# A change to a kernel

A Trainium2 kernel in raw Bass. Each change is traced through the code before it is run; then its result is given, and at the end why.

## The inputs

From the reference program:

~~~python
kernel_name = 'mk_adj_preln_d2_adj_r2_1968fb'
_drawn_inputs = setup_inputs
def setup_inputs(seed: int=0):
    np.random.seed(seed)
    _w = jnp.asarray
    def _rec_inputs():
        import jax
        import jax.numpy as jnp
        _gk = jax.random.key(seed)
        x = -0.0005207 + 1.001 * jax.random.normal(jax.random.fold_in(_gk, 1), (8192, 128), jnp.float32)
        _a = jax.random.bernoulli(jax.random.fold_in(_gk, 2), 0.000976562, (8192, 8192))
        adj = _a.astype(jnp.int32)
        return (x, adj)
    x, adj = _rec_inputs()
    def _L0_gnn_setup():
        import jax, jax.numpy as jnp
        import numpy as np
        N, D = (4096, 128)
        NEG_BIG = -9000000000000000.0
        key = jax.random.key(seed)
        k1, k2, k3 = jax.random.split(key, 3)
        h = jax.random.normal(k1, (N, D), dtype=jnp.float32)
        adj = jax.random.randint(k2, (N, N), 0, 2, dtype=jnp.int32)
        bound = np.sqrt(6.0 / (2 * D + 1)).astype(np.float32)
        a = jax.random.uniform(k3, (2 * D, 1), dtype=jnp.float32, minval=-bound, maxval=bound)
        return {'h': h, 'adj': adj, 'a': a}
    _L0_gnn_all = _L0_gnn_setup()
    _L0_gnn_in = {k: v for k, v in _L0_gnn_all.items() if k in ('a',)}
    del _L0_gnn_all
    def _L1_gnn_setup():
        import jax, jax.numpy as jnp
        import numpy as np
        N = 4096
        IN_F = 128
        OUT_F = 128
        key = jax.random.key(seed)
        k_v, k_adj, k1, k2, k3, kb = jax.random.split(key, 6)
        stdv = 1.0 / np.sqrt(OUT_F)
        V = jax.random.normal(k_v, (N, IN_F), dtype=jnp.float32)
        adj = jax.random.randint(k_adj, (N, N), 0, 4, dtype=jnp.int32)
        w1 = jax.random.uniform(k1, (IN_F, OUT_F), jnp.float32, -stdv, stdv)
        w2 = jax.random.uniform(k2, (IN_F, OUT_F), jnp.float32, -stdv, stdv)
        w3 = jax.random.uniform(k3, (IN_F, OUT_F), jnp.float32, -stdv, stdv)
        bias = jax.random.uniform(kb, (OUT_F,), jnp.float32, -stdv, stdv)
        return {'V': V, 'adj': adj, 'w1': w1, 'w2': w2, 'w3': w3, 'bias': bias}
    _L1_gnn_all = _L1_gnn_setup()
    _L1_gnn_in = {k: v for k, v in _L1_gnn_all.items() if k in ('w1', 'w2', 'w3', 'bias')}
    del _L1_gnn_all
    return {'x': x, 'adj': adj, 'L0_gnn_a': _L0_gnn_in['a'], 'L1_gnn_w1': _L1_gnn_in['w1'], 'L1_gnn_w2': _L1_gnn_in['w2'], 'L1_gnn_w3': _L1_gnn_in['w3'], 'L1_gnn_bias': _L1_gnn_in['bias']}
def setup_inputs(seed=0):
    import zlib
    import numpy as np
    out = dict(_drawn_inputs(seed))
    spreads = {}
    factors = {}
    for name, (base, spread) in spreads.items():
        noise = np.random.default_rng([zlib.crc32(name.encode()), seed]).standard_normal(out[name].shape)
        drawn = base * np.exp(spread * noise) if base else spread * noise
        out[name] = jnp.asarray(drawn.astype(out[name].dtype))
    for name, factor in factors.items():
        out[name] = (out[name] * factor).astype(out[name].dtype)
    return out
~~~

## The kernel

This version passes the check below. Parts that the changes do not touch are left out, as marked.

~~~python
import itertools
from contextlib import ExitStack
import concourse.bass as bass
from concourse import mybir
P = 128
N = 8192
D = 128
NT = N // P
WB = 1024
NB = N // WB
TB = WB // P
GT = 4
NG = NT // GT
GW = GT * WB
NPAIR = NT // 2
MP = NB * NG // 2
D1 = D + 1
CH = 4
NCH = NT // CH
LC = 8
H = NB // 2
KC = LC // CH
NLC = NT // LC
# ... lines 24 to 45 stand in the diff
F32 = mybir.dt.float32
F16 = mybir.dt.float16
BF16 = mybir.dt.bfloat16
F8 = mybir.dt.float8e4
U8 = mybir.dt.uint8
I32 = mybir.dt.int32
ALU = mybir.AluOpType
ACT = mybir.ActivationFunctionType
AX = mybir.AxisListType.X
def unit_order(i):
# ... lines 56 to 63 stand in the diff
    return [next(early) if pos in at else next(late) for pos in range(UB)]
UNITS = [(i, pos, p) for i in range(NB) for pos, p in enumerate(unit_order(i))]
AT = {(i, p): n for n, (i, pos, p) in enumerate(UNITS)}
def direct(n):
# ... lines 68 to 84 stand in the diff
    def __enter__(self):
        self.ctx.__enter__()
# ... lines 87 to 89 left out
    def sb(self, name, shape, dt=F32):
        return self.ctx.enter_context(self.nc.sbuf_tensor(f"{self.name}_{name}", shape, dt))
    def ps(self, name, shape, dt=F32):
        return self.ctx.enter_context(self.nc.psum_tensor(f"{self.name}_{name}", shape, dt))
    def sem(self, name):
        return self.ctx.enter_context(self.nc.semaphore(f"{self.name}_{name}"))
    def pool_dma_sem(self, name):
        return self.nc.alloc_semaphore(f"{self.name}_{name}")
def constants(nc, ph):
    ident = ph.sb("ident", [P, P])
    ones = ph.sb("ones", [P, P])
    cleared, made, filled = ph.sem("cleared"), ph.sem("made"), ph.sem("filled")
# ... lines 102 to 114 left out
def normalise(nc, ph, block, src, h, on_pe, act_step, dve_step, dve_first=None, src_out=None, sp_last=None,
# ... lines 116 to 120 left out
    counted, averaged, biased, rooted, inverted, shifted, normed = (
        ph.sem(n) for n in ("counted", "averaged", "biased", "rooted", "inverted", "shifted", "normed"))
    tiles = src.rearrange("(t p) d -> p t d", p=P)
    def span(c):
        return slice(c * LC, (c + 1) * LC)
# ... lines 126 to 134 left out
    def _(act):
        for c in range(NLC + 2):
# ... lines 137 to 139 left out
            if 1 <= c <= NLC:
                act.wait_ge(shifted, c)
                for t in range((c - 1) * LC, c * LC):
                    nc.scalar.activation(h[:, t, 0:D], h[:, t, 0:D], ACT.Relu, bias=shift[:, t:t + 1],
                                         scale=rstd[:, t:t + 1]).then_inc(normed, 1)
# ... lines 145 to 176 left out
def scores_phase(nc, name, ident, ones, x, a2, h, h1c, h2c, mean_h, h1b=None):
    with Phase(nc, name) as ph:
# ... lines 179 to 181 left out
        total = ph.sb("total", [P, LC, D])
# ... lines 183 to 188 left out
        a_wide, turned, hT_ready, projected, spread, taken, copied, averaged_h, totalled = (
# ... lines 190 to 192 left out
        with nc.Block() as block:
# ... lines 194 to 225 left out
            def act_step(act, k):
# ... lines 227 to 267 left out
def general_maxima(nc, ident, ones, adjG, h1c, h2c, mb):
    with Phase(nc, "mx") as ph:
        adj = ph.sb("adj", [P, 2, WB], I32)
        off = ph.sb("off", [P, 2, WB])
        best = ph.sb("best", [P, WB])
        top = ph.sb("top", [P, NT])
# ... lines 274 to 278 left out
        adj_in = [ph.sem(f"adj_in{b}") for b in range(2)]
        adj_used = [ph.sem(f"adj_used{b}") for b in range(2)]
        best_set, turned, topped, m_ready = (
            ph.sem(n) for n in ("best_set", "turned", "topped", "m_ready"))
# ... lines 283 to 354 left out
        adj = ph.sb("adj", [P, 2, WB], I32)
# ... lines 356 to 364 left out
        part = ph.sb("part", [P, TB, D])
        mh = ph.sb("mh", [P, TB, D])
        xin = ph.sb("xin", [P, TB, D])
        adj_in = [ph.sem(f"adj_in{b}") for b in range(2)]
# ... lines 369 to 373 left out
        z_ready, e_ready, drained, fin, x_in, x_out = (
            ph.sem(n) for n in ("z_ready", "e_ready", "drained", "fin", "x_in", "x_out"))
        FIN = 7
        xt = x.rearrange("(i t p) d -> i p t d", p=P, t=TB)
        x1t = x1.rearrange("(i t p) d -> i p t d", p=P, t=TB)
# ... lines 379 to 473 left out
def values_phase(nc, ident, x1, ws, h, vw):
    K = len(ws)
    with Phase(nc, "va") as ph:
# ... lines 477 to 480 left out
        w_in = ph.pool_dma_sem("w_in")
        turned, hT_ready, projected, taken = (
            ph.sem(n) for n in ("turned", "hT_ready", "projected", "taken"))
        with nc.Block() as block:
# ... lines 485 to 504 left out
            def act_step(act, k):
# ... lines 506 to 523 left out
def general_kinds(nc, adjG, vw, x1, bias, out):
    K = 3
    with Phase(nc, "ki") as ph:
        adj = ph.sb("adj", [P, 2, WB], I32)
# ... lines 528 to 530 left out
        xin = ph.sb("xin", [P, TB, D])
        brow = ph.sb("brow", [P, D])
        adj_in = [ph.sem(f"adj_in{b}") for b in range(2)]
        m_ready = [ph.sem(f"m_ready{b}") for b in range(2)]
        m_used = [ph.sem(f"m_used{b}") for b in range(2)]
        b_in, fin, x_in, x_out = (ph.sem(n) for n in ("b_in", "fin", "x_in", "x_out"))
        FIN = 2
        x1t = x1.rearrange("(i t p) d -> i p t d", p=P, t=TB)
# ... lines 539 to 619 left out
CHUNKS = [(k, c) for k in range(H) for c in range(2)]
# ... lines 621 to 623 left out
USED_TO = [sum(1 for e in range(f % SLOTS, f + 1, SLOTS) if LOADS[e][1] < NG - 1) for f in range(len(LOADS))]
LEAD = 5
def pairs_of(factors):
    return factors[:, :].rearrange("p (t k d) -> p t k d", t=NT, k=2)
def fast_layers(nc, ident, x, adjG, a2, a_rows, w1, bias, a8d, rise_row, part_row, x1, out, bad):
    FIN, WEIGH, NCK = 2 * TB, 5, len(CHUNKS)
    NDIRECT = DIRECT_TO[NU - 1]
    with Phase(nc, "fp") as ph:
        spread_ok = ph.sb("spread_ok", [P, 1])
        mean_h = ph.sb("mean_h", [P, D])
# ... lines 634 to 641 stand in the diff
        h = values[:, :].rearrange("p (t d) -> p t d", d=D1)
        vw = values[:, 0:NT * D].bitcast(F16).rearrange("p (t k d) -> p t k d", k=2, d=D)
        xin, tmp = ph.sb("xin", [P, TB, D]), ph.sb("tmp", [P, TB, D])
        part = ph.sb("part", [D, 2, 512])
        alone, den, inv = (ph.sb(n, [P, TB]) for n in ("alone", "den", "inv"))
        hT = ph.sb("hT", [D, 2, CH * P])
        seen = ph.sb("seen", [P, WB], I32)
# ... lines 649 to 651 left out
        ends, top = ph.sb("ends", [P, 2]), ph.sb("top", [P, 2])
        big, power, inverse, scale, unscale = (
# ... lines 654 to 659 left out
        nh2, z, srise, off, src, srcs = (
            ph.sb(n, [P, NT]) for n in ("nh2", "z", "srise", "off", "src", "srcs"))
# ... lines 662 to 668 left out
        def slots(name, n):
# ... lines 670 to 678 stand in the diff
        turned, hT_ready, projected, upper, lower = named("turned", "hT_ready", "projected", "upper", "lower")
        ended, topped, scaled, scaled0 = named("ended", "topped", "scaled", "scaled0")
        go, act_step, dve_step, pe_step, sp_step, pool_step = named(
            "go", "act_step", "dve_step", "pe_step", "sp_step", "pool_step")
        made, loaded = ph.sem("made"), slots("loaded", NLC)
        counted0, averaged0, biased0, rooted0, inverted0, shifted0, normed0 = named(
            "counted0", "averaged0", "biased0", "rooted0", "inverted0", "shifted0", "normed0")
        multiplied, dotted, turned0, hT_ready0, scored, taken, wide_one, totalled, meant, mean_out = named(
            "multiplied", "dotted", "turned0", "hT_ready0", "scored", "taken", "wide_one", "totalled", "meant", "mean_out")
        ended0, crossed, spread, topped0, bounded, exped, paired, risen, rise_out, rowed, rowed_out, warmed = named(
            "ended0", "crossed", "spread", "topped0", "bounded", "exped", "paired", "risen", "rise_out", "rowed",
            "rowed_out", "warmed")
        weighted, headed, tailed = named("weighted", "headed", "tailed")
        a_in, across_in = ph.pool_dma_sem("a_in"), ph.pool_dma_sem("across_in")
# ... lines 693 to 700 stand in the diff
        ot = out.rearrange("(s c t p) d -> s p c t d", p=P, t=4, s=2)
        ef = pairs_of(factors)
        tiles = x.rearrange("(t p) d -> p t d", p=P)
        across = rise[:, 1, 0:2 * D].rearrange("p (k d) -> p k d", k=2)
        product = tmp[:, :, :].rearrange("p (k t) d -> p k t d", k=2)
        total = part[:, :, :].rearrange("p k w -> p (k w)").rearrange("p (t d) -> p t d", d=D)
        flat = rise_row.rearrange("t p -> (t p)")
# ... lines 708 to 718 stand in the diff
            return bank[:, 3 * (i % 2) + k, :]
        def near(half):
            return bank[:, 6 + half, :]
        def span(c):
            return slice(c * LC, (c + 1) * LC)
        def chunk(c):
            return bank[:, PAIRS[c // 2][c % 2], :]
        with nc.Block() as block:
            @block.sync
# ... lines 728 to 746 stand in the diff
                        before = LOADS[f - SLOTS]
                        if before[1] == NG - 1:
                            sp.wait_ge(moved, len(CHUNKS) * (2 - before[0]))
# ... lines 750 to 782 stand in the diff
                    if i == 1:
                        act.wait_ge(b_in, 16)
                    else:
                        act.wait_ge(part_kept, 16 * (i - 1))
                    act.sem_inc(act_step, 1)
                    for half in range(2):
                        nc.scalar.activation(part[:, half, :], near(half), ACT.Identity, bias=bcol[:, 0:1],
                                             scale=unscale[:, 0:1]).then_inc(part_out, 1)
                def root(i):
                    act.wait_ge(biased, i + 1)
                    nc.scalar.activation(std[:, :], var[:, :], ACT.Sqrt).then_inc(rooted, 1)
                def norm(i):
                    act.wait_ge(shifted, i + 1)
                    if i:
                        act.wait_ge(turned, i * 2)
                    act.sem_inc(act_step, 1)
                    for t in range(TB):
                        nc.scalar.activation(tmp[:, t, :], xin[:, t, :], ACT.Relu, bias=shift[:, t:t + 1],
                                             scale=rstd[:, t:t + 1]).then_inc(normed, 1)
                def copy(i):
                    if i:
                        act.wait_ge(projected, i * 2)
                    for k in range(2):
                        act.wait_ge(turned, i * 2 + k + 1)
# ... lines 807 to 824 stand in the diff
                        nc.scalar.activation(std0[:, span(c)], var0[:, span(c)], ACT.Sqrt).then_inc(rooted0, 1)
                    if c == NLC - 1:
                        nc.scalar.activation(warm[:, :], std0[:, 0:1], ACT.Exp, scale=0.0).then_inc(warmed, 1)
                    if 1 <= c <= NLC:
                        act.wait_ge(shifted0, c)
                        for t in range((c - 1) * LC, c * LC):
                            nc.scalar.activation(h[:, t, 0:D], h[:, t, 0:D], ACT.Relu, bias=shift0[:, t:t + 1],
                                                 scale=rstd0[:, t:t + 1]).then_inc(normed0, 1)
                    if c >= 2:
                        for k in range((c - 2) * KC, (c - 1) * KC):
                            if k in BY_PE:
                                m = BY_PE.index(k)
                                act.wait_ge(turned0, m + 1)
# ... lines 838 to 871 stand in the diff
                heads(NB - 1)
                for r in range(2):
                    for c in range(NCK):
                        act.wait_ge(summed, r * NCK + c + 1)
                        act.dma_start(ot[1 - r][:, c], rows[:, c, :, :]).then_inc(stored, 16)
# ... lines 877 to 888 stand in the diff
                nc.gpsimd.affine_select(out=ident[:, :], in_=ident[:, :], compare_op=ALU.not_equal, fill=1.0,
                                        base=0, pattern=[[-1, P]], channel_multiplier=1).then_inc(made, 1)
                nc.gpsimd.memset(both_ones[:, :], 1.0).then_inc(wide_one, 1)
                nc.gpsimd.memset(nth[:, :], 1.0 / N).then_inc(wide_one, 1)
# ... lines 893 to 899 stand in the diff
                    if c == 0:
                        nc.gpsimd.tensor_copy(total[:, :, :], now).then_inc(totalled, 1)
# ... lines 902 to 942 stand in the diff
                        pool.wait_ge(masks_used, NU)
                    else:
                        pool.wait_ge(stored, 16 * NCK)
                    pool.sem_inc(pool_step, 1)
                    pool.dma_start(rows[:, :, :, :], x1h[s]).then_inc(rows_in, 16)
                    if s:
# ... lines 949 to 956 stand in the diff
                                   part_row[H * s + first:H * s + H].rearrange("i d k w -> d i k w")
                                   ).then_inc(part_in, 16)
                pool.wait_ge(judged, 4)
                nc.gpsimd.partition_all_reduce(worst[:, :], nok[:, :], P, bass.bass_isa.ReduceOp.max
                                               ).then_inc(reduced, 1)
            @block.vector
# ... lines 963 to 969 stand in the diff
                        dve.wait_ge(rise_in, 16 * i)
                    dve.sem_inc(dve_step, 1)
                    for jj in range(2):
                        j = 2 * p + jj
                        nc.vector.scalar_tensor_tensor(
                            out=both[:, n % MASKS, jj, :, :].rearrange("p w k -> p (w k)").bitcast(F32),
                            in0=rise[:, i % 2, :], scalar=ranks[:, 1, j:j + 1],
                            in1=a8[:, n % KEPT, jj * WB:(jj + 1) * WB].bitcast(U8),
                            op0=ALU.max, op1=ALU.mult).then_inc(masks_ready, 1)
                def check(n):
                    if DIRECT_TO[n] > 1:
                        dve.wait_ge(checked, DIRECT_TO[n] - 1)
                    nc.vector.scalar_tensor_tensor(
                        out=seen[:, 0:UNIT // 4], in0=a8[:, n % KEPT, :].bitcast(I32), scalar=OTHER_BITS,
                        in1=seen[:, 0:UNIT // 4], op0=ALU.bitwise_and, op1=ALU.bitwise_or).then_inc(checked, 1)
                def check_again(f):
# ... lines 986 to 988 left out
                    for at, i in enumerate(each):
                        if done + at:
                            dve.wait_ge(summed_up, done + at)
# ... lines 992 to 995 left out
                def finish(i):
                    dve.wait_ge(masks_used, (i + 1) * UB)
# ... lines 998 to 1034 left out
                def tails(i):
                    for k in range(2):
                        dve.wait_ge(upper, i * 2 + k + 1)
                        at = i * TB + k * CH
# ... lines 1039 to 1048 left out
                def weight_scale():
# ... lines 1050 to 1060 left out
                    nc.vector.tensor_scalar(scale[:, :], inverse[:, :], float(D), None, ALU.mult).then_inc(scaled, 1)
                def judge():
# ... lines 1063 to 1065 left out
                    nc.vector.tensor_scalar(clean[:, :], spread_ok[:, :], -1.0, 1.0, ALU.mult,
                                            ALU.add).then_inc(judged, 1)
# ... lines 1068 to 1072 left out
                def take(first, last):
                    m, many = BY_PE.index(first), last - first + 1
                    got = bank[:, 2 + (m == NPE - 1), 2 * CH * m:2 * CH * (m + many)].rearrange("p (t k) -> p k t", k=2)
                    nc.vector.tensor_copy(hc[:, :, first * CH:(last + 1) * CH], got).then_inc(taken, 1)
                def dot(k):
                    at, m = k * CH, BY_DVE.index(k)
                    dve.wait_ge(normed0, at + CH)
# ... lines 1080 to 1082 left out
                    dve.sem_inc(dve_step, 1)
                    nc.vector.tensor_tensor(product, h[:, at:at + CH, 0:D].unsqueeze(1).to_broadcast([P, 2, CH, D]),
                                            across.unsqueeze(2).to_broadcast([P, 2, CH, D]), ALU.mult
# ... lines 1086 to 1094 stand in the diff
                    if c < NLC:
                        dve.wait_ge(loaded[c], 16)
                        for t in range(c * LC, (c + 1) * LC):
                            nc.vector.bn_stats(out=stats0[:, t, :], in_=h[:, t, 0:D]).then_inc(counted0, 1)
                        for t in range(c * LC, (c + 1) * LC):
                            dve.wait_ge(counted0, t + 1)
                            nc.vector.bn_aggr(out=mv0[:, t, :], in_=stats0[:, t, :]).then_inc(averaged0, 1)
                        dve.wait_ge(averaged0, (c + 1) * LC)
                        nc.vector.tensor_scalar(var0[:, span(c)], mv0[:, span(c), 1], EPS, None,
                                                ALU.add).then_inc(biased0, 1)
# ... lines 1105 to 1107 left out
                    if 1 <= c <= NLC:
                        dve.wait_ge(rooted0, c)
                        nc.vector.reciprocal(rstd0[:, span(c - 1)], std0[:, span(c - 1)]).then_inc(inverted0, 1)
# ... lines 1111 to 1140 left out
                nc.vector.tensor_scalar(z[:, :], h1c, top0[:, 0:1], 0.0, ALU.add, ALU.max).then_inc(topped0, 1)
                dve.wait_ge(topped0, 2)
                nc.vector.tensor_scalar(srise[:, :], z[:, :], SPREAD, None, ALU.min).then_inc(bounded, 1)
                nc.vector.tensor_tensor(width[:, :], top0[:, 0:1], top0[:, 1:2], ALU.add).then_inc(topped0, 1)
                dve.wait_ge(exped, 1)
                nc.vector.tensor_scalar(srcs[:, :], src[:, :], SCALE, None, ALU.mult).then_inc(scaled0, 1)
# ... lines 1147 to 1156 left out
                nc.vector.tensor_scalar(ranks[:, :, :].rearrange("p k t -> p (k t)"),
                                        pair[:, :, :, :].rearrange("p k t s -> p (k t s)").bitcast(F32),
                                        1.0 / MARK_BYTE, None, ALU.mult).then_inc(paired, 1)
                dve.wait_ge(topped0, 3)
                nc.vector.tensor_scalar(spread_ok[:, :], width[:, :], SPREAD, None, ALU.is_le).then_inc(topped0, 1)
                value_tails(0)
                dve.wait_ge(risen, 2)
                nc.vector.tensor_copy(rise[:, 0, 512:WB], bank[:, 5, :]).then_inc(rise_out, 1)
                dve.wait_ge(rise_out, 2)
                dve.wait_ge(paired, 5)
# ... lines 1167 to 1176 stand in the diff
                    if i == 0 and pos == 22:
                        dve.wait_ge(meant, 1)
                        nc.vector.tensor_copy(mean_h[:, :], bank[:, 7, 0:D]).then_inc(mean_out, 1)
                        dve.wait_ge(mean_out, 1)
                    if direct(n):
                        check(n)
                    if i == 0 and pos == 26:
                        weight_scale()
                    if i:
                        if pos == MASKS - 1:
# ... lines 1187 to 1194 left out
                dve.wait_ge(checked, NDIRECT)
# ... lines 1196 to 1202 left out
                for s in (1, 0):
# ... lines 1204 to 1210 left out
                    for c in range(NCK + 1):
# ... lines 1212 to 1221 left out
                        if c:
                            dve.wait_ge(flipped, m)
                            nc.vector.tensor_tensor(rows[:, c - 1, :, :],
                                                    chunk(c - 1).rearrange("p (t d) -> p t d", d=D),
                                                    rows[:, c - 1, :, :], ALU.add).then_inc(summed, 1)
# ... lines 1227 to 1230 left out
            def _(pe):
                def weigh(n):
                    i, pos, p = UNITS[n]
                    pe.wait_ge(masks_ready, 2 * (n + 1))
                    if pos == 0 and i >= 2:
                        pe.wait_ge(fin, FIN * (i - 1))
                        pe.wait_ge(lower, 2 * (i - 1))
                    pe.sem_inc(pe_step, 1)
                    for jj in range(2):
                        j = 2 * p + jj
                        for t in range(TB):
                            fresh = pos == 0 and jj == 0 and t % PART == 0
                            hi = both[:, n % MASKS, jj, t * P:(t + 1) * P, 1]
                            lo = both[:, n % MASKS, jj, t * P:(t + 1) * P, 0]
                            nc.tensor.matmul(acc(i, t), hi, ef[:, j, 0, :], start=fresh, stop=False,
                                             skip_group_check=True)
                            nc.tensor.matmul(acc(i, t), hi, ef[:, j, 1, :], start=False, stop=False,
                                             skip_group_check=True)
                            last = nc.tensor.matmul(acc(i, t), lo, ef[:, j, 0, :], start=False, stop=False,
                                                    skip_group_check=True)
                    last.then_inc(masks_used, 1)
# ... lines 1252 to 1258 stand in the diff
                    pe.sem_inc(pe_step, 1)
                    for jj in range(2):
                        j = 2 * p + jj
                        for k in range(2):
                            for half in range(2):
                                at = jj * WB + half * 512
                                last = nc.tensor.matmul(near(half), vw[:, j, k, :], a8[:, n % KEPT, at:at + 512],
                                                        start=(first and jj == 0 and k == 0), stop=False,
                                                        skip_group_check=True)
                    last.then_inc(direct_done, 1)
                def turn(i):
                    for k in range(2):
                        pe.wait_ge(normed, i * TB + (k + 1) * CH)
                        pe.wait_ge(fin, FIN * (i + 1))
# ... lines 1273 to 1317 left out
                for k in range(NPE + 1):
                    if k < NPE:
# ... lines 1320 to 1322 left out
                        pe.sem_inc(pe_step, 1)
# ... lines 1324 to 1327 left out
                    if k >= 1:
                        c = k - 1
                        pe.wait_ge(hT_ready0, c + 1)
                        for t in range(CH):
                            at = 2 * (CH * c + t)
# ... lines 1333 to 1345 left out
                                                   ranks[:, 0, t:t + 1].to_broadcast([P, P]), ident[:, :])
                    last.then_inc(risen, 1)
# ... lines 1348 to 1357 stand in the diff
                        for t in range(2):
                            last = nc.tensor.matmul(bank[:, 7, 0:D], nth[:, :], total[:, t, :], start=(t == 0),
                                                    stop=(t == 1))
                        last.then_inc(meant, 1)
                    if i == 1 and pos == 0:
                        pe.wait_ge(w_in, 16)
                        pe.wait_ge(rowed, 2)
                        pe.wait_ge(mean_out, 1)
                    if i:
                        if pos == 14:
# ... lines 1368 to 1421 left out
def graph_layers(nc, x, adjG, a2, a_rows, w1, w2, w3, bias, out):
    x1 = nc.dram_tensor("x1_scratch", (N, D), F32, kind="Internal").ap()
    a8d = nc.dram_tensor("a8_scratch", (NB * NG, P, GW), U8, kind="Internal").ap()
    rise_row = nc.dram_tensor("rise_scratch", (NT, P), F32, kind="Internal").ap()
    part_row = nc.dram_tensor("part_scratch", (NB, D, 2, 512), F32, kind="Internal").ap()
# ... lines 1427 to 1458 left out
~~~

## The check

Each version is built for the chip and then run in the instruction-level simulator with its race detector on. The run must end, and the outputs must be finite and agree with the reference within bounds. A version can fail by a data race, a semaphore race, a deadlock, NaN or inf, wrong values, a read of memory that it has not written, or a refusal by the build. The simulator fills memory that was never written with NaN and refuses most reads of bytes that still belong to an earlier tile. The race detector takes semaphore waits and drains, with what follows from them, as order. Queue order serves between TensorE's matmuls and transposes, except in the row-tile case below; on another engine it does not order a compute instruction's write after an earlier compute instruction's read, whatever the distance. It also counts as data races, when nothing orders them, two engines on one PSUM bank and 32-partition quadrant, reads included; two matmuls from different row tiles of one tiling mode into one bank and quadrant; and two Pool instructions in which different Q7 cores both read or both write the same 16 partitions, the cores being counted from each operand's start partition. A wait on an engine's compute instruction covers its earlier compute instructions. Most reads of SBUF or PSUM bytes last written under another tensor's name are refused, padding included.

## Change 1, to the kernel above

~~~diff
--- before.py
+++ after.py
@@ -24,22 +24,24 @@
 BY_DVE = (2, 5, 7, 10, 13, 15)
 BY_PE = [k for k in range(NCH) if k not in BY_DVE]
 NPE = len(BY_PE)
+PARTS = [slice(0, 2), slice(2, 4), slice(4, LC)] + [slice(g * LC, (g + 1) * LC) for g in range(1, NLC)]
 PE_RUNS = [(0, 1), (3, 4), (6, 6), (8, 9), (11, 12), (14, 14)]
 EPS = 1e-5
 SLOPE = 0.01
 SPREAD = 8.0
 SCALE = 4096.0
 LIFT = 16.0
-MARK = 2.0
-MARK_BYTE = 64.0
-OTHER_BITS = -0x40404041
+MARK = 2.0 ** -9
+MARK_BYTE = 1.0
+OTHER_BITS = -0x01010102
 TOP_BITS = -(1 << 13)
 UNIT = 2 * WB
 UB = NT // 2
 NU = NB * UB
-RAW = 6
-KEPT = 12
-EARLY = 2
+KEPT = 36
+FLIGHT = 12
+AGAIN_AT = 4
+PART_AT = 28
 MASKS = 3
 PART = 3
 LOW = -3.0e38
@@ -56,8 +58,6 @@
     old = TB // 2 * i
     if i == 1:
         at = [19, 23, 27, 31]
-    elif i == 2:
-        at = [UB - 1 - (old - 1 - k) * 24 // old for k in range(old)]
     else:
         at = [UB - 1 - (old - 1 - k) * UB // old for k in range(old)]
     early, late = iter(range(old)), iter(range(old, UB))
@@ -68,17 +68,7 @@
     i, pos, p = UNITS[n]
     return p < TB // 2 * i
 DIRECT_TO = list(itertools.accumulate(int(direct(n)) for n in range(NU)))
-STORED_TO = [sum(1 for m in range(n % KEPT, n + 1, KEPT) if not direct(m)) for n in range(NU)]
-class Adjacency:
-    def __init__(self, ph, adjG):
-        self.adjG = adjG
-        self.raw = ph.sb("adj", [P, RAW, UNIT], I32)
-        self.adj_in = [ph.sem(f"adj_in{b}") for b in range(RAW)]
-    def load(self, sp, n):
-        i, pos, p = UNITS[n]
-        sp.dma_start(self.raw[:, n % RAW, :],
-                     self.adjG[i * NG + p // 2, :, p % 2 * 2:p % 2 * 2 + 2, :].rearrange("p t w -> p (t w)")
-                     ).then_inc(self.adj_in[n % RAW], 16)
+STORED_TO = [sum(1 for m in range(n % FLIGHT, n + 1, FLIGHT) if not direct(m)) for n in range(NU)]
 class Phase:
     def __init__(self, nc, name):
         self.nc, self.name, self.ctx = nc, name, ExitStack()
@@ -634,8 +624,6 @@
         factors = ph.sb("ef", [P, NT * 2 * D1], F16)
         rise = ph.sb("rise", [P, 2, WB])
         ranks = ph.sb("ranks", [P, 2, NT])
-        edges = Adjacency(ph, adjG)
-        raw, adj_in = edges.raw, edges.adj_in
         a8 = ph.sb("a8", [P, KEPT, UNIT], F8)
         both = ph.sb("both", [P, MASKS, 2, WB, 2], F16)
         values = ph.sb("values", [P, NT * D1])
@@ -670,9 +658,10 @@
             return [ph.sem(f"{name}{b}") for b in range(n)]
         def named(*names):
             return [ph.sem(n) for n in names]
-        a8_out = slots("a8_out", KEPT)
-        kept, masks_ready, masks_used, direct_done, checked = named(
-            "kept", "masks_ready", "masks_used", "direct_done", "checked")
+        a8_out = slots("a8_out", FLIGHT)
+        adj_in = [ph.pool_dma_sem(f"adj_in{b}") for b in range(FLIGHT)]
+        masks_ready, masks_used, direct_done, checked = named(
+            "masks_ready", "masks_used", "direct_done", "checked")
         weighed, fin, part_out, unseen = named("weighed", "fin", "part_out", "unseen")
         counted, averaged, biased, rooted, inverted, shifted, normed = named(
             "counted", "averaged", "biased", "rooted", "inverted", "shifted", "normed")
@@ -693,8 +682,8 @@
         a8_in, used = slots("a8_in", SLOTS), slots("used", SLOTS)
         summed_up, moved, flipped, summed, stored, judged, reduced = named(
             "summed_up", "moved", "flipped", "summed", "stored", "judged", "reduced")
-        x_in, x_out, w_in, b_in, rise_in, rows_in, part_kept, part_in = (
-            ph.pool_dma_sem(n) for n in ("x_in", "x_out", "w_in", "b_in", "rise_in", "rows_in", "part_kept", "part_in"))
+        x_in, x_out, rise_in, part_kept = named("x_in", "x_out", "rise_in", "part_kept")
+        w_in, b_in, rows_in, part_in = (ph.pool_dma_sem(n) for n in ("w_in", "b_in", "rows_in", "part_in"))
         xt = x.rearrange("(i t p) d -> i p t d", p=P, t=TB)
         x1t = x1.rearrange("(i t p) d -> i p t d", p=P, t=TB)
         x1h = x1.rearrange("(s c t p) d -> s p c t d", p=P, t=4, s=2)
@@ -708,11 +697,13 @@
         spare = factors[:, :].bitcast(F32)
         oT = spare[:, 0:NCK * 512].rearrange("p (c w) -> p c w", c=NCK)
         rows = spare[:, NCK * 512:2 * NCK * 512].rearrange("p (c t d) -> p c t d", c=NCK, t=4)
-        partT = a8[:, :, :].rearrange("p b w -> p (b w)").bitcast(F32)[:, 0:NCK * 512].rearrange(
+        partT = a8[:, PART_AT:PART_AT + 8, :].rearrange("p b w -> p (b w)").bitcast(F32).rearrange(
             "p (c w) -> p c w", c=NCK)
-        again = [raw[:, 2 * k:2 * k + 2, :].rearrange("p b w -> p (b w)").bitcast(F8) for k in range(RAW // 2)]
+        again = [a8[:, AGAIN_AT + 8 * k:AGAIN_AT + 8 * k + 8, :].rearrange("p b w -> p (b w)") for k in range(3)]
         again.append(both[:, 0:2, :, :, :].rearrange("p b j w k -> p (b j w k)").bitcast(F8))
         again = [a.rearrange("p (k j w) -> p k j w", k=H, j=GT) for a in again]
+        def in_by(n):
+            return 16 * (n // FLIGHT + 1)
         def acc(i, t):
             return bank[:, 3 * (i % 2) + t // PART, t % PART * D1:(t % PART + 1) * D1]
         def side(i, k):
@@ -728,19 +719,18 @@
             def _(sp):
                 for c in range(NLC):
                     sp.dma_start(h[:, span(c), 0:D], tiles[:, span(c), :]).then_inc(loaded[c], 16)
-                for n in range(RAW):
-                    edges.load(sp, n)
                 for n in range(NU):
                     i, pos, p = UNITS[n]
                     if n == 0:
                         sp.wait_ge(rowed, 2)
                         sp.dma_start(rise_row, row[:, :]).then_inc(rowed_out, 16)
-                    sp.wait_ge(kept, n + 1)
-                    if n + RAW < NU:
-                        edges.load(sp, n + RAW)
                     if not direct(n):
+                        sp.wait_ge(adj_in[n % FLIGHT], in_by(n))
+                        if STORED_TO[n] > 1:
+                            sp.wait_ge(a8_out[n % FLIGHT], 16 * (STORED_TO[n] - 1))
+                        sp.sem_inc(sp_step, 1)
                         sp.dma_start(a8d[i * NG + p // 2, :, p % 2 * UNIT:(p % 2 + 1) * UNIT],
-                                     a8[:, n % KEPT, :].bitcast(U8)).then_inc(a8_out[n % KEPT], 16)
+                                     a8[:, n % KEPT, :].bitcast(U8)).then_inc(a8_out[n % FLIGHT], 16)
                 for f, (s, g, each) in enumerate(LOADS):
                     k = f % SLOTS
                     if f >= SLOTS:
@@ -750,33 +740,27 @@
                         else:
                             sp.wait_ge(used[k], USED_TO[f - SLOTS])
                         sp.wait_ge(summed_up, CHECKED_TO[f - SLOTS])
-                    elif k >= RAW // 2:
+                    elif k == 3:
                         sp.wait_ge(masks_used, NU)
+                    else:
+                        for b in range(AGAIN_AT + 8 * k, AGAIN_AT + 8 * k + 8):
+                            n = max(range(b, NU, KEPT))
+                            sp.wait_ge(masks_ready, 2 * (n + 1))
+                            sp.wait_ge(direct_done, DIRECT_TO[n])
+                            sp.wait_ge(checked, DIRECT_TO[n])
+                            sp.wait_ge(a8_out[n % FLIGHT], 16 * STORED_TO[n])
                     for i in each:
                         for p in (2 * g, 2 * g + 1):
                             n = AT[i, p]
-                            sp.wait_ge(a8_out[n % KEPT], 16 * STORED_TO[n])
+                            sp.wait_ge(a8_out[n % FLIGHT], 16 * STORED_TO[n])
                     sp.sem_inc(sp_step, 1)
                     for i in each:
                         sp.dma_start(again[k][:, i % H, :, :].rearrange("p j w -> p (j w)").bitcast(U8),
                                      a8d[i * NG + g]).then_inc(a8_in[k], 16)
-                for b in range(KEPT):
-                    sp.wait_ge(a8_out[b], 16 * max(STORED_TO[n] for n in range(b, NU, KEPT)))
+                for b in range(FLIGHT):
+                    sp.wait_ge(a8_out[b], 16 * max(STORED_TO[b::FLIGHT]))
             @block.scalar
             def _(act):
-                def convert(n):
-                    act.wait_ge(adj_in[n % RAW], 16 * (n // RAW + 1))
-                    old = n - KEPT
-                    if old >= 0:
-                        act.wait_ge(masks_ready, 2 * (old + 1))
-                        if direct(old):
-                            act.wait_ge(direct_done, DIRECT_TO[old])
-                            act.wait_ge(checked, DIRECT_TO[old])
-                        else:
-                            act.wait_ge(a8_out[old % KEPT], 16 * STORED_TO[old])
-                    act.sem_inc(act_step, 1)
-                    nc.scalar.activation(a8[:, n % KEPT, :], raw[:, n % RAW, :], ACT.Copy, scale=MARK,
-                                         saturate=False).then_inc(kept, 1)
                 def partial(i):
                     act.wait_ge(direct_done, DIRECT_TO[(i + 1) * UB - 1])
                     act.wait_ge(scaled, 5)
@@ -807,18 +791,43 @@
                         nc.scalar.activation(hT[:, k, :], side(i, k), ACT.Copy).then_inc(hT_ready, 1)
                 def heads(i):
                     act.wait_ge(scaled, 5)
-                    act.wait_ge(tailed, NLC + 1)
+                    act.wait_ge(tailed, len(PARTS))
                     for k in range(2):
                         act.wait_ge(projected, i * 2 + k + 1)
                         at = i * TB + k * CH
                         nc.scalar.activation(vw[:, at:at + CH, 0, :], side(i, k).rearrange("p (t d) -> p t d", d=D),
                                              ACT.Copy, scale=scale[:, 0:1]).then_inc(upper, 1)
-                def weigh_values(g, first=0, to=LC):
+                def weigh_values(q):
                     act.wait_ge(scaled0, 1)
-                    act.wait_ge(totalled, g + 1)
-                    for t in range(g * LC + first, g * LC + to):
+                    act.wait_ge(totalled, PARTS[q].start // LC + 1)
+                    for t in range(PARTS[q].start, PARTS[q].stop):
+                        nc.scalar.activation(ef[:, t, 0, :], h[:, t, :], ACT.Copy, scale=srcs[:, t:t + 1]
+                                             ).then_inc(headed, 1)
                         nc.scalar.activation(h[:, t, :], h[:, t, :], ACT.Copy, scale=srcs[:, t:t + 1]
                                              ).then_inc(weighted, 1)
+                def fetch(i):
+                    if i:
+                        act.wait_ge(normed, i * TB)
+                        act.wait_ge(x_out, i * 16)
+                    act.sem_inc(act_step, 1)
+                    act.dma_start(xin[:, :, :], xt[i]).then_inc(x_in, 16)
+                def rise_for(i):
+                    if i > 1:
+                        act.wait_ge(masks_ready, 2 * UB * (i - 1) + 1)
+                    else:
+                        act.wait_ge(rowed_out, 16)
+                    act.sem_inc(act_step, 1)
+                    act.dma_start(rise[:, i % 2, :], flat[i * WB:(i + 1) * WB].partition_broadcast(P)
+                                  ).then_inc(rise_in, 16)
+                def keep_rows(i):
+                    act.wait_ge(fin, (i + 1) * FIN)
+                    act.sem_inc(act_step, 1)
+                    act.dma_start(x1t[i], xin[:, :, :]).then_inc(x_out, 16)
+                def keep_part(i):
+                    act.wait_ge(part_out, 2 * i)
+                    act.sem_inc(act_step, 1)
+                    act.dma_start(part_row[i], part[:, :, :]).then_inc(part_kept, 16)
+                fetch(0)
                 for c in range(NLC + 2):
                     if c < NLC:
                         act.wait_ge(biased0, c + 1)
@@ -838,34 +847,32 @@
                                 if m >= 2:
                                     act.wait_ge(scored, m - 1)
                                 nc.scalar.activation(hT[:, m % 2, :], bank[:, m % 2, :], ACT.Copy).then_inc(hT_ready0, 1)
-                for n in range(EARLY):
-                    convert(n)
                 act.wait_ge(bounded, 2)
                 nc.scalar.activation(src[:, :], off[:, :], ACT.Exp).then_inc(exped, 1)
                 nc.scalar.activation(grown[:, 1, :], off[:, :], ACT.Exp, scale=SLOPE - 1.0).then_inc(exped, 1)
                 nc.scalar.activation(grown[:, 0, :], srise[:, :], ACT.Exp, scale=1.0 - SLOPE).then_inc(exped, 1)
-                weigh_values(0, 0, 2)
-                weigh_values(0, 2, LC)
+                weigh_values(0)
                 act.wait_ge(risen, 1)
                 nc.scalar.activation(rise[:, 0, 0:512], bank[:, 4, :], ACT.Copy).then_inc(rise_out, 1)
-                for n in range(NU):
-                    i, pos, p = UNITS[n]
-                    if n >= EARLY:
-                        convert(n)
-                    if i == 0 and n % 4 == 1 and n // 4 + 1 < NLC:
-                        weigh_values(n // 4 + 1)
-                    if i:
-                        if pos == 2 + LEAD and i > 1:
-                            partial(i - 1)
-                        if pos == 8:
-                            root(i - 1)
-                        if pos == 12:
-                            norm(i - 1)
-                        if pos == 16:
-                            copy(i - 1)
-                        if pos == 18:
-                            heads(i - 1)
+                for q in range(1, len(PARTS)):
+                    weigh_values(q)
+                    if q == 3:
+                        rise_for(1)
+                for i in range(1, NB):
+                    if i > 1:
+                        partial(i - 1)
+                        keep_part(i - 1)
+                    if i + 1 < NB:
+                        rise_for(i + 1)
+                    keep_rows(i - 1)
+                    root(i - 1)
+                    norm(i - 1)
+                    fetch(i)
+                    copy(i - 1)
+                    heads(i - 1)
                 partial(NB - 1)
+                keep_part(NB - 1)
+                keep_rows(NB - 1)
                 root(NB - 1)
                 norm(NB - 1)
                 copy(NB - 1)
@@ -877,12 +884,21 @@
                 act.wait_ge(stored, 2 * NCK * 16)
             @block.gpsimd
             def _(pool):
-                def fetch(i):
-                    if i:
-                        pool.wait_ge(normed, i * TB)
-                        pool.wait_ge(x_out, i * 16)
+                def load(n):
+                    i, pos, p = UNITS[n]
+                    old = n - KEPT
+                    if n >= FLIGHT:
+                        pool.wait_ge(adj_in[n % FLIGHT], in_by(n - FLIGHT))
+                    if old >= 0:
+                        pool.wait_ge(masks_ready, 2 * (old + 1))
+                        if direct(old):
+                            pool.wait_ge(direct_done, DIRECT_TO[old])
+                            pool.wait_ge(checked, DIRECT_TO[old])
+                        pool.wait_ge(a8_out[old % FLIGHT], 16 * STORED_TO[old])
                     pool.sem_inc(pool_step, 1)
-                    pool.dma_start(xin[:, :, :], xt[i]).then_inc(x_in, 16)
+                    pool.dma_start(a8[:, n % KEPT, :].bitcast(U8),
+                                   adjG[i * NG + p // 2, :, p % 2 * 2:p % 2 * 2 + 2, :].rearrange("p t w -> p (t w)")
+                                   ).then_inc(adj_in[n % FLIGHT], 16)
                 pool.dma_start(aw[:, :], a2).then_inc(a_in, 16)
                 nc.gpsimd.memset(ident[:, :], 0.0).then_inc(made, 1)
                 pool.wait_ge(made, 1)
@@ -893,7 +909,6 @@
                 pool.dma_start(rise[:, 1, 0:2 * D], a_rows.partition_broadcast(P)).then_inc(across_in, 16)
                 pool.dma_start(wt[:, :], w1).then_inc(w_in, 16)
                 pool.dma_start(bcol[:, :], bias.unsqueeze(1)).then_inc(b_in, 16)
-                fetch(0)
                 for c in range(NLC):
                     pool.wait_ge(normed0, (c + 1) * LC)
                     now = h[:, span(c), 0:D]
@@ -902,41 +917,21 @@
                     else:
                         pool.wait_ge(totalled, c)
                         nc.gpsimd.tensor_tensor(total[:, :, :], total[:, :, :], now, ALU.add).then_inc(totalled, 1)
-                for g in range(NLC):
-                    if g == 0:
-                        pool.wait_ge(weighted, 2)
-                        nc.gpsimd.tensor_copy(ef[:, 0:2, 0, :], h[:, 0:2, :]).then_inc(headed, 1)
-                    pool.wait_ge(weighted, (g + 1) * LC)
-                    at = g * LC + 2 * (g == 0)
-                    nc.gpsimd.tensor_copy(ef[:, at:(g + 1) * LC, 0, :], h[:, at:(g + 1) * LC, :]).then_inc(headed, 1)
-                    if g == 3:
-                        for k in range(2):
-                            pool.wait_ge(totalled, NLC + k)
-                            many = 4 >> k
-                            nc.gpsimd.tensor_tensor(total[:, 0:many, :], total[:, 0:many, :],
-                                                    total[:, many:2 * many, :], ALU.add).then_inc(totalled, 1)
-                        pool.wait_ge(ended, 3)
-                        nc.gpsimd.partition_all_reduce(top[:, :], ends[:, :], P, bass.bass_isa.ReduceOp.max
-                                                       ).then_inc(topped, 1)
-                    if g == 1:
-                        pool.wait_ge(rowed_out, 16)
-                        pool.sem_inc(pool_step, 1)
-                        pool.dma_start(rise[:, 1, :], flat[WB:2 * WB].partition_broadcast(P)).then_inc(rise_in, 16)
-                for i in range(NB):
-                    if i + 2 < NB:
-                        pool.wait_ge(masks_ready, 2 * UB * (i + 1) + 1)
-                        pool.sem_inc(pool_step, 1)
-                        pool.dma_start(rise[:, i % 2, :], flat[(i + 2) * WB:(i + 3) * WB].partition_broadcast(P)
-                                       ).then_inc(rise_in, 16)
-                    pool.wait_ge(fin, (i + 1) * FIN)
-                    pool.sem_inc(pool_step, 1)
-                    pool.dma_start(x1t[i], xin[:, :, :]).then_inc(x_out, 16)
-                    if i:
-                        pool.wait_ge(part_out, 2 * i)
-                        pool.sem_inc(pool_step, 1)
-                        pool.dma_start(part_row[i], part[:, :, :]).then_inc(part_kept, 16)
-                    if i + 1 < NB:
-                        fetch(i + 1)
+                    for n in range(4 * c, 4 * c + 4):
+                        load(n)
+                for n in range(4 * NLC, KEPT):
+                    load(n)
+                pool.wait_ge(weighted, 2 * LC)
+                for k in range(2):
+                    pool.wait_ge(totalled, NLC + k)
+                    many = 4 >> k
+                    nc.gpsimd.tensor_tensor(total[:, 0:many, :], total[:, 0:many, :],
+                                            total[:, many:2 * many, :], ALU.add).then_inc(totalled, 1)
+                pool.wait_ge(ended, 3)
+                nc.gpsimd.partition_all_reduce(top[:, :], ends[:, :], P, bass.bass_isa.ReduceOp.max
+                                               ).then_inc(topped, 1)
+                for n in range(KEPT, NU):
+                    load(n)
                 for s in (1, 0):
                     if s:
                         pool.wait_ge(x_out, 16 * NB)
@@ -949,8 +944,8 @@
                         pool.wait_ge(part_kept, 16 * (NB - 1))
                         pool.wait_ge(direct_done, NDIRECT)
                         pool.wait_ge(checked, NDIRECT)
-                        for b in range(KEPT):
-                            pool.wait_ge(a8_out[b], 16 * max(STORED_TO[n] for n in range(b, NU, KEPT)))
+                        for b in range(FLIGHT):
+                            pool.wait_ge(a8_out[b], 16 * max(STORED_TO[b::FLIGHT]))
                     first = 0 if s else 1
                     pool.sem_inc(pool_step, 1)
                     pool.dma_start(partT[:, 2 * first:NCK, :].rearrange("p (i k) w -> p i k w", k=2),
@@ -963,7 +958,7 @@
             def _(dve):
                 def masks(n):
                     i, pos, p = UNITS[n]
-                    dve.wait_ge(kept, n + 1)
+                    dve.wait_ge(adj_in[n % FLIGHT], in_by(n))
                     if n >= MASKS:
                         dve.wait_ge(masks_used, n - MASKS + 1)
                     if pos == 0 and i >= 1:
@@ -1086,9 +1081,9 @@
                                             ).then_inc(multiplied, 1)
                     dve.wait_ge(multiplied, m + 1)
                     nc.vector.reduce_sum(hc[:, :, at:at + CH], product, AX).then_inc(dotted, 1)
-                def value_tails(part):
-                    dve.wait_ge(headed, part + 1)
-                    of = slice(0, 2) if part == 0 else slice(2, LC) if part == 1 else span(part - 1)
+                def value_tails(q):
+                    of = PARTS[q]
+                    dve.wait_ge(weighted, of.stop)
                     nc.vector.tensor_tensor(ef[:, of, 1, :], h[:, of, :], ef[:, of, 0, :],
                                             ALU.subtract).then_inc(tailed, 1)
                 for c in range(NLC + 1):
@@ -1167,10 +1162,10 @@
                 for n in range(NU):
                     i, pos, p = UNITS[n]
                     masks(n)
-                    if n == 0:
-                        value_tails(1)
+                    if n < 2:
+                        value_tails(n + 1)
                     elif i == 0 and n % 4 == 2 and n // 4 + 1 < NLC:
-                        value_tails(n // 4 + 2)
+                        value_tails(n // 4 + 3)
                     if i == 0 and pos == 2:
                         dve.wait_ge(rowed, 1)
                         nc.vector.tensor_copy(row[:, :], bank[0:NT, 6, P:2 * P]).then_inc(rowed, 1)
@@ -1252,7 +1247,7 @@
                 def add_near(n):
                     i, pos, p = UNITS[n]
                     first = DIRECT_TO[n] - 1 == DIRECT_TO[i * UB - 1]
-                    pe.wait_ge(kept, n + 1)
+                    pe.wait_ge(adj_in[n % FLIGHT], in_by(n))
                     pe.wait_ge(lower, 2 * (p // CH + 1))
                     if first and i > 1:
                         pe.wait_ge(part_out, 2 * (i - 1))
@@ -1348,10 +1343,10 @@
                 nc.tensor.transpose(bank[0:NT, 6, P:2 * P], ranks[:, 0, :], ident[:, :]).then_inc(rowed, 1)
                 for n in range(NU):
                     i, pos, p = UNITS[n]
-                    if n < 2:
+                    if n < 3:
                         pe.wait_ge(tailed, n + 1)
                     elif i == 0 and n % 4 == 0:
-                        pe.wait_ge(tailed, 2 + n // 4)
+                        pe.wait_ge(tailed, 3 + n // 4)
                     if i == 0 and pos == 18:
                         pe.wait_ge(totalled, NLC + 2)
                         pe.wait_ge(topped0, 1)
~~~

### Trace

1. The hunks, in the diff's order.
   - Constants: `PARTS` is new; `MARK = 2.0 ** -9`, `MARK_BYTE = 1.0`, `OTHER_BITS = -0x01010102`; `KEPT` goes from 12 to 36; `FLIGHT = 12`, `AGAIN_AT = 4`, `PART_AT = 28`; `RAW` and `EARLY` are gone.
   - `unit_order` drops its case for i == 2. `STORED_TO` counts by `FLIGHT`. The class `Adjacency` and its `raw` buffer go.
   - Semaphores: 12 `a8_out`, 12 Pool-type `adj_in`; `kept` goes; `x_in`, `x_out`, `rise_in`, `part_kept` become ordinary ones.
   - `partT` and three `again` views move inside `a8`; `in_by` is new.
   - SP: no adjacency loads, new waits on stores and reloads.
   - ACT: `convert` goes; `weigh_values` writes `ef` and `h`; `fetch`, `rise_for`, `keep_rows`, `keep_part` arrive.
   - Pool: `load(n)` casts int32 to bytes by DMA; the `ef` copies go.
   - DVE and PE: waits on `adj_in`; `value_tails` waits on `weighted`; `tailed` is recounted.

2. Space and shapes. Before, `raw` took 6*2048*4 = 49152 bytes and `a8` 12*2048 = 24576, together 73728. Now `a8` takes 36*2048 = 73728. The sum is unchanged. Each `again[k]` for k below 3 covers 8 slots, 16384 bytes = H*GT*WB = 4*4*1024: slots 4..11, 12..19 and 20..27. `partT` covers 28..35, 16384 bytes = 4096 fp32 = 8*512. The regions are disjoint.

3. Is the casting load legal? It is `pool.dma_start(a8[...].bitcast(U8), adjG[...])`, an int32 source into a uint8 destination. The Trainium skill's DMA page allows a cast only on the GpSimd path, and this is that path. An edge becomes byte 0x01, which as an e4 value is the subnormal 2^-9, equal to `MARK`. `MARK_BYTE` 1.0 keeps the DVE product of a byte and a rank unscaled. The complement of 0x01010101 is -0x01010102, so `check` looks at all other bits. The lines using `MARK` in the scale are left out.

4. Can `adj_in` be met by mixed increments? For n = 12, `load` waits `adj_in[0]` at in_by(0) = 16 before issuing; n = 24 waits 32; n = 255 waits in_by(243) = 336 on slot 3. Only one DMA is in flight per semaphore, so every wait names a full landing. This closes.

5. Slot reuse. For n = 36, old = 0: `masks_ready` at 2, and `a8_out[0]` at 16*STORED_TO[0] = 16. For a direct old unit, `direct_done` and `checked` are also awaited. That covers DVE, PE and the store. SP's store waits `adj_in[n % FLIGHT]` first. The reload into slots 4..27 waits, for the last n in each slot, masks, direct work, checks and stores. `partT` follows `masks_used` at NU on Pool together with `direct_done`, `checked` and the `a8_out` waits. No gap.

6. Progress at the start. Pool loads 0..3 follow `normed0` at 8, and 32..35 come after the loop. It then waits `weighted` at 16. ACT's parts give 2, 4, 8, 16 for q = 0..3, and q = 3 needs `totalled` at 2, already produced. `rise_for(1)` comes after q = 3 and waits `rowed_out`, which needs DVE at n = 2. There `value_tails(3)` waits `weighted` at 16, already issued by ACT. No cycle.

7. `tailed` counts. DVE calls q = 0, then 1 and 2 at n = 0 and 1, then n//4+3 at n = 2, 6, ..., 26, ending at 9. That makes 10 = len(PARTS). PE waits 1, 2, 3 for n = 0, 1, 2 (tiles 0:2, 2:4, 4:8), 4 at n = 4 (tiles 8:16), and 10 at n = 28 (tiles 56:64). All counts match.

8. The `rise` and `xin` DMAs on ACT. `across` lies in `rise[:, 1, ...]`; its readers on DVE precede the second `rowed` increment, so `rowed_out` orders the overwrite. For i = 2, `rise_for` waits `masks_ready` at 2*32*1+1 = 65, past the block that read slot 0. `keep_rows(0)` waits `fin` at FIN, and `fetch(1)` waits `normed` at 8 and `x_out` at 16. Closed.

9. The `h` accesses inside `weigh_values`. The loop issues, for each t,
   `nc.scalar.activation(ef[:, t, 0, :], h[:, t, :], ... ).then_inc(headed, 1)`
   and directly after it
   `nc.scalar.activation(h[:, t, :], h[:, t, :], ... ).then_inc(weighted, 1)`.
   Before the change, ACT only rewrote `h[:, t, :]`, and Pool read it after a wait on `weighted`. Now ACT first reads columns 0..128 of tile t for `ef` and then writes the same 516 bytes per partition. What orders that write behind the read?

10. First trip, q = 0, t = 0: the waits are `scaled0` at 1 and `totalled` at 1, both before the first activation. The read increments `headed` to 1; the write follows with nothing between. Middle, q = 4, t = 16: the waits are `scaled0` and `totalled` at 3, again ahead of both. Last, q = 9, t = 63: `totalled` at 8, same pattern. `headed` is incremented 64 times, but its former waiter in `value_tails` was changed to `weighted`, and no changed line waits on it. No drain appears either. By the check's statement, queue order on ACT does not order a write after an earlier read, whatever the distance. The two accesses overlap on all 128 partitions, so this is an unordered pair on every schedule.

11. Might an unprinted line help? `weigh_values` is printed in full, so nothing can stand between the two instructions. The DVE reader of `ef` and `h` waits `weighted` at `of.stop`, whose ACT instruction covers the earlier `ef` write; that reader is ordered.

12. Weighing. Space, slot reuse, counts and progress close. The read-then-write of `h[:, t, :]` on ACT has no wait and is met early, at t = 0, before any mask feeds the accumulation. The values themselves would probably come out right in issue order, so the race detector should be the first to object. The forecast is a data race on `h`.

Verdict before the run: it fails with a data race (chance of passing: 6 in 100).

### Result

The version passed the check. It also gave the right result on a Trainium2 chip.

## Why change 1 passed

A near version failed with a semaphore race:

~~~text
SemaphoreRace: Activation (I-1295) increments semaphore 214:fp_rise_in from 16 to 32 and is not ordered after DVE (I-3614)'s wait for it >= 16, which can be met by Activation (I-1184) (incremented it to 16) and also by this update: on hardware the wait may pass after either.
~~~

From that version to this one:

~~~diff
--- before.py
+++ after.py
@@ -814,5 +814,5 @@
                 def rise_for(i):
                     if i > 1:
-                        act.wait_ge(masks_ready, 2 * UB * (i - 1))
+                        act.wait_ge(masks_ready, 2 * UB * (i - 1) + 1)
                     else:
                         act.wait_ge(rowed_out, 16)
~~~

`rise_in` is where the near version broke: the `rise` loads moved from Pool to `rise_for(i)` on ACT, and one semaphore counts every DMA that `rise_for` issues. `masks(n)` adds 2 to `masks_ready` per unit. Block 0 ends at 64, so a wait for 64 already protects the bytes of `rise[:, 0, :]`. Only `masks(32)` executes `dve.wait_ge(rise_in, 16 * i)` with i = 1, and its first increment gives 65.

With `2 * UB * (i - 1)`, `rise_for(2)` could issue at 64, before DVE had passed its wait for 16. The message names this: the update from 16 to 32 is not ordered after that wait, which I-1184 or I-1295 can meet. The `+ 1` demands 65, hence a passed wait. At i = 7 it demands 385, the first mask of block 6.

The rule comes from the message. The Trainium skill's DMA page gives the harm: two DMAs in flight on one semaphore can fill a count before the first has landed. The near version's harm on a chip was not run.

`load(n)` meets the same page rule by `pool.wait_ge(adj_in[n % FLIGHT], in_by(n - FLIGHT))`: the earlier DMA has landed before the later one issues. That this also satisfies the checker is inferred from the pass.

The trace in hindsight. Steps 9, 10 and 12 went wrong. They made a certain race of the `ef` activation reading `h[:, t, :]` followed by the ACT activation rewriting it. The pair is real and no printed wait stands between them, and the check as worded does not order a write after an earlier read on ACT. The run nevertheless accepted it and the chip result was right. No printed line or message says which rule lets it through; the Trainium skill calls ScalarE's queue strict FIFO. The step should have called the failure possible, not certain on every schedule.

Step 8 reached the deciding number, 65, but justified it only by reads of slot 0, for which 64 suffices. It never asked about `dve.wait_ge(rise_in, 16 * i)`, so it missed what the extra 1 does. The printed `masks` shows that wait before the 65th increment. Step 4's counts hold. The passing version contains the pair that steps 9 and 10 blamed; no second fault was named.

To carry over. When repeated DMAs that share one completion semaphore move to another queue and a consumer waits for each count in turn, check that each new issue follows the consumer's wait for the previous count, or at least the previous landing, as well as the last read of the buffer.
